# A change to a kernel

A Trainium2 kernel in raw Bass. Each change is traced through the code before it is run; then its result is given, and at the end why.

## The inputs

The reference program's inputs, by name, type and shape:

~~~text
L0_attn_x: float32 [8, 512, 512]
L0_attn_qkv_w: float32 [1536, 512]
L0_attn_qkv_norm_w: float32 [512]
L0_attn_proj_w: float32 [512, 512]
L0_attn_proj_norm_w: float32 [512]
L0_attn_norm_w: float32 [512]
L0_attn_s: float32 [16]
L0_ffn_W1: float32 [2048, 512]
L0_ffn_W2: float32 [512, 2048]
L0_ffn_W3: float32 [2048, 512]
~~~

## The kernel

This version passes the check below. Parts that the changes do not touch are left out, as marked.

~~~python
from contextlib import ExitStack
import numpy as np
import concourse.bass as bass
from concourse import mybir
ALU = mybir.AluOpType
ACT = mybir.ActivationFunctionType
AX = mybir.AxisListType
F32 = mybir.dt.float32
F16 = mybir.dt.float16
I32 = mybir.dt.int32
P = 128
EXPONENT = 0x7F800000
LN_EPS = 1e-5
RMS_EPS = float(np.finfo(np.float32).eps)
OUT_NORM_EPS = 1e-6
TINY = 1e-30
X_SCALE = 2.0 ** 11
W_SCALE = 2.0 ** 15
QKV_SCALE = 2.0 ** 6
SCORE_SCALE = 2.0 ** -20
def macaron_kernel(nc, x, qkv_w, qkv_norm_w, proj_w, proj_norm_w, norm_w, s, w1, w2, w3, out):
    B, T, D = x.shape
    H = w1.shape[0]
    HEADS = s.shape[0]
    HD = D // HEADS
    TT = T // P
    KT = D // P
    HT = H // P
    HG = P // HD
    GROUPS = HEADS // HG
    QKV_T = 3 * D // P
    PROJ_T = D // P
    QK_SCALE = float(HD) ** -0.5
    STAGES = 4
    FOURTHS = 4
    BUTTERFLIES = HT.bit_length() - 1
    assert (D, T, HG, QKV_T, PROJ_T, HT) == (512, 512, 4, 12, 4, 16)
    HID_SCALE = W_SCALE / D
    ctx = ExitStack()
    with ctx:
        def sb(name, shape, dt=F32):
            return ctx.enter_context(nc.sbuf_tensor(name, shape, dt))
        def sem(name):
            return ctx.enter_context(nc.semaphore(name))
# ... lines 45 to 50 left out
        xin = sb("xin", [P, TT, D])
        xt_whole = sb("xt", [P, KT * T])
# ... lines 53 to 64 left out
        at, offsets, start = {}, {}, 0
# ... lines 66 to 69 left out
        x1 = at["x1"].rearrange("p (t d) -> p t d", t=TT)
        x2 = at["x2"].rearrange("p (t d) -> p t d", t=TT)
        yt = at["yt"].bitcast(F16).rearrange("p (a k t) -> p a k t", a=2, k=KT)
        hid = at["hid"].bitcast(F16).rearrange("p (b a t) -> p b a t", b=2, a=2)
        gate, hfull, qdec, flow = at["gate"], at["hfull"], at["qdec"], at["flow"]
        BLOCKS = 3
# ... lines 76 to 83 left out
        parts_dram = nc.dram_tensor("parts_dram", [2, 2, P, 2, T], F16, kind="Internal").ap()
        x1_dram = nc.dram_tensor("x1_dram", [B, P, TT, D], F32, kind="Internal").ap()
        x2_dram = nc.dram_tensor("x2_dram", [B, P, TT, D], F32, kind="Internal").ap()
        hid_dram = nc.dram_tensor("hid_dram", [HT, P, 2, T], F16, kind="Internal").ap()
        norm_dram = nc.dram_tensor("norm_dram", [B, TT, P, 2 * D], F16, kind="Internal").ap()
        def as_rows(operand):
            whole = at["yt"] if operand is yt else xt_whole[:]
            return whole.rearrange("p (t d) -> p t d", t=TT)
        def values(buffer):
            return buffer.rearrange("p t d -> p (t d)").bitcast(F16).rearrange("p (t g a e) -> p t g a e", t=TT, g=GROUPS, a=2)
        state = at["state"].rearrange("p (c e) -> p c e", c=TT - 1)
        first = sizes["x1"] + sizes["hid"] + sizes["gate"] + sizes["hfull"]
        w2n = work[:, first:first + KT * H].rearrange("p (t h) -> p t h", t=KT)
        wst = work[:, first:first + 16 * D].rearrange("p (r d) -> p r d", r=16)
        w2c = [gate, hfull]
        early = w2t[:].rearrange("p a j d -> p (a j d)").bitcast(F32)
        n_stage = STAGES * 2 * D
        stage = early[:, 0:n_stage].rearrange("p (b m d) -> p b m d", b=STAGES, m=2)
        w2p = early[:, n_stage:n_stage + H]
        w2p_dve = early[:, 0:H]
        qst = early[:, n_stage + H:n_stage + H + 4 * D].rearrange("p (r d) -> p r d", r=4)
        x_next = mask[:].rearrange("p h t -> p (h t)").rearrange("p (t d) -> p t d", t=TT)
        w_parts = [q_parts[:], k_parts[:]] + [v.bitcast(F16).rearrange("p (a d) -> p a d", a=2)
# ... lines 107 to 136 left out
        half = sb("half", [P, 4])
        asum = sb("asum", [P, 16])
        asum_all = sb("asum_all", [P, 16])
        tiny = sb("tiny", [P, 16])
# ... lines 141 to 149 left out
        def bank(name):
            return ctx.enter_context(nc.psum_tensor(name, [P, 512], F32))
        g_bank, l_bank = bank("g_bank"), bank("l_bank")
        d_bank = [bank(f"d_bank{t}") for t in range(TT)]
        a_bank = [bank("a_bank0"), bank("a_bank1")]
        had_bank = [g_bank, l_bank]
        a_bank16 = [b[:].bitcast(F16).rearrange("p (a k t) -> p a k t", a=2, k=KT) for b in a_bank]
        x_loaded, y_stored = sem("x_loaded"), sem("y_stored")
        g_ready, l_ready, d_ready = sem("g_ready"), sem("l_ready"), sem("d_ready")
        d_step = sem("d_step")
        gate_ready, hfull_ready = sem("gate_ready"), sem("hfull_ready")
        hi_ready, lo_ready = sem("hi_ready"), sem("lo_ready")
        res_done = sem("res_done")
# ... lines 163 to 171 left out
        x1_stored, x2_stored, x2_back, x1_fetched = sem("x1_stored"), sem("x2_stored"), sem("x2_back"), sem("x1_fetched")
# ... lines 173 to 180 left out
        rows_loaded, x_next_loaded = sem("rows_loaded"), sem("x_next_loaded")
        w_loaded = [sem(f"w_loaded{b}") for b in range(STAGES)]
        w2_loaded = [sem(f"w2_loaded{t}") for t in range(KT)]
        qst_loaded = sem("qst_loaded")
        wst_loaded = [sem(f"wst_loaded{q}") for q in range(FOURTHS)]
        pool_const, dve_const, act_const = sem("pool_const"), sem("dve_const"), sem("act_const")
        pool_chain, dve_chain = sem("pool_chain"), sem("dve_chain")
        w_ss, w_sc = sem("w_ss"), sem("w_sc")
        w_hi, w_lo = sem("w_hi"), sem("w_lo")
        w_turned = [sem(f"w_turned{b}") for b in range(4)]
        w2_ss, w2_but, w2_but_dve, w2_tops, w2_all, w2_f = sem("w2_ss"), sem("w2_but"), sem("w2_but_dve"), sem("w2_tops"), sem("w2_all"), sem("w2_f")
        w2_had, w2_hi, w2_lo = sem("w2_had"), sem("w2_hi"), sem("w2_lo")
        q_sum, q_all, q_scales, q_scaled, q_tern = (sem("q_sum"), sem("q_all"), sem("q_scales"), sem("q_scaled"),
                                                    sem("q_tern"))
        decay_numbers, decay_rates, decay_exp = sem("decay_numbers"), sem("decay_rates"), sem("decay_exp")
        decay_top, decay_fit = sem("decay_top"), sem("decay_fit")
        ORDER = [("ffn1", 0), ("ffn1", 1), ("ffn1", 2), ("ffn1", 3), ("ffn2", 0), ("ffn1", 4), ("ffn2", 1), ("ffn2", 2),
                 ("ffn1", 5), ("ffn2", 3), ("ffn1", 6), ("ffn2", 4), ("ffn1", 7), ("ffn2", 5), ("ffn2", 6), ("ffn2", 7)]
        PER = 3 * HT
        def add(slots, at, steps):
            slots.setdefault(at, []).extend(steps)
        def feed_forward(n, slots):
            base = PER * (n - 2)
            which, batch = ORDER[n]
            steps = [("begin", n)]
            for j in range(HT):
                steps += [("gate", j)] + slots.get(base + 3 * j, []) + [("lin", j)] + slots.get(base + 3 * j + 1, [])
                if j:
                    steps += [("down", j - 1)]
                steps += [("low", j)] + slots.get(base + 3 * j + 2, [])
            if which == "ffn2":
                steps += [("back", batch)]
            return steps + [("down", HT - 1)] + [("resid", t) for t in range(TT)]
        def norm_steps(key):
            return ([[("stat", key)], [("prep", (key, 0))]]
                    + [[("split", (key, t - 1)), ("prep", (key, t))] for t in range(1, TT)] + [[("split", (key, TT - 1))]])
        def attention_slots():
            slots, taken = {}, {}
            def norm(at, key):
                for i, steps in enumerate(norm_steps(key)):
                    assert at + i not in taken, (key, at + i, taken[at + i])
                    taken[at + i] = key
                    add(slots, at + i, steps)
            for b in range(B):
                at = FIRST_NORM + PERIOD * b
                if b:
                    add(slots, at - 4, [("fetch", b)])
                norm(at, ("qkv", b))
                at += 14
                for g in range(GROUPS):
# ... lines 231 to 257 left out
        FIRST_NORM, PERIOD, GROUP_PERIOD = -13, 78, 12
        SCALED = [slice(0, 1), slice(1, 2)] + [slice(j, j + 2) for j in range(2, HT, 2)]
        def scaled(j):
            return 1 + next(n for n, js in enumerate(SCALED) if j < js.stop)
        def first_steps(slots):
# ... lines 263 to 265 left out
            steps += [("turn", (key, t)) for t in range(1, TT)] + [("wscale", 1), ("wprep", 2), ("wprep", 3)]
            steps += [("wsum", 2), ("wsum", 3), ("wscale", 2)]
            own = {}
            for i, part in enumerate(norm_steps(("ffn1", 1))):
                add(own, 10 + 2 * i, part)
            for j in range(HT):
                steps += [("gate", j)]
# ... lines 273 to 279 left out
                if j < HT - 4 and j % 2:
                    steps += [("wscale", (j + 5) // 2)]
                steps += [("low", j)] + own.get(2 * j + 1, [])
            steps += [("begin", 1), ("next_x", 2)]
            own = {}
            for q in range(2 * KT):
                add(own, 3 * q // 2, [("w2sum", q)])
            flies = [("fly", (t, st)) for t in range(KT - 1) for st in range(BUTTERFLIES)]
            for i, fly in enumerate(flies):
                add(own, i // 2, [fly])
            for st in range(BUTTERFLIES):
                add(own, 7 + 3 * st, [("dve_fly", (st, 0))])
                add(own, 8 + 3 * st, [("dve_fly", (st, 1))])
            for q, at in enumerate((6, 9, 18, 20)):
                add(own, at, [("qsum", q)])
            for i, part in enumerate(norm_steps(("ffn1", 2))):
                add(own, 19 + 2 * i, part)
            add(own, 22, [("wtop", 0)])
            add(own, 30, [("wfit", 0), ("qmean", 0)])
            for j in range(HT):
                steps += [("gate", j)] + own.get(2 * j, []) + [("lin", j)] + own.get(2 * j + 1, []) + [("low", j)]
            for j in range(HT + 1):
# ... lines 302 to 325 left out
        SAME_HOME = {9: 0, 10: 1, 11: 5, 12: 6, 13: 7, 14: 8, 15: 9}
        SLOTS = attention_slots()
        STEPS = first_steps(SLOTS)
        for n in range(2, 2 * B):
            STEPS += feed_forward(n, SLOTS)
        def bank_use(step, arg):
            if step in ("turn", "v"):
                return arg[1] % 2, 2
            if step == "proj":
                return arg[1] % 2, 1
            if step in ("w2turn", "qturn"):
                return arg % 2, 1
            if step == "pv":
                return (1, 1) if arg[2] == 0 else None
            return {"q": (0, 1), "k": (0, 1), "score": (0, 1), "kturn": (1, 1), "kv": (1, 1)}.get(step)
        USES, COPIED, NORM, LN_NORM, FETCHED, fills, copies, written = {}, {}, {}, {}, {}, [0, 0], [0, 0], 0
        for step, arg in STEPS:
# ... lines 343 to 360 left out
        def filled(step, arg):
            return USES[step, arg]
        def copied(step, arg, b):
            return COPIED[step, arg][b]
        def operand_of(n):
            return zt if n == 1 else yt if n % 2 else xt
        class FeedForward:
            def __init__(self, n):
                self.n, (self.which, self.batch), self.x = n, ORDER[n], operand_of(n)
        def norm_source(key):
            kind, b = key
            if kind == "ffn1":
                return {1: x_next, 2: x_next, 3: x1}.get(b, xin)
            return x1 if kind == "qkv" else x2
        def flips(key, t):
            return 16 * (2 * (NORM[key] - 1) + t // 2 + 1)
        def outputs_before(n):
            return sum(1 for which, _ in ORDER[:n] if which == "ffn2")
        def hidden(n, j):
            return first_hid[j] if n == 0 else hid[:, j % 2]
        block = ctx.enter_context(nc.Block())
        @block.sync
        def _(sp):
            def load_chunk(j):
                for m, mat in enumerate((w1, w3)):
                    sp.dma_start(stage[:, j % STAGES, m, :], mat[P * j:P * (j + 1), :]).then_inc(w_loaded[j % STAGES], 16)
            def quarter(q):
                src = qkv_w[q * D:(q + 1) * D, :] if q < 3 else proj_w
                return src.rearrange("(c p) d -> p c d", p=P)
            def load_quarter(q):
                for half in range(2):
                    rows_h = slice(2 * half, 2 * half + 2)
                    sp.dma_start(qst[:, rows_h, :], quarter(q)[:, rows_h, :]).then_inc(qst_loaded, 16)
            def load_w2(t, half):
                cols = slice(half * H // 2, (half + 1) * H // 2)
                sp.dma_start(w2n[:, t, cols], w2[P * t:P * (t + 1), cols]).then_inc(w2_loaded[t], 16)
            load_chunk(0)
            sp.dma_start(xin[:], x[0].rearrange("(t p) d -> p t d", p=P)).then_inc(x_loaded, 16)
            for j in range(1, STAGES):
                load_chunk(j)
            sp.dma_start(x_next, x[1].rearrange("(t p) d -> p t d", p=P)).then_inc(x_next_loaded, 16)
            x_tiles = x.rearrange("b (t p) d -> (b t) p d", p=P)
            out_tiles = out.rearrange("b (t p) d -> (b t) p d", p=P)
            def operand_free(n):
                if n >= 4:
                    sp.wait_ge(l_ready, HT * (n - 1))
                    if ORDER[n - 2][0] == "ffn2":
                        sp.wait_ge(y_stored, 16 * outputs_before(n - 1))
            for step, arg in STEPS:
                if step == "begin":
                    f = FeedForward(arg)
                    n = f.n
                elif step == "wprep":
                    c, m = divmod(arg, 2)
                    sp.wait_ge(w_lo, arg + 1)
                    sp.dma_start_transpose((w1t, w3t)[m][:, :, :, P * c:P * (c + 1)].rearrange("p a k h -> p (a k) h"),
                                           w_parts[arg % 4].rearrange("p a d -> p (a d)")).then_inc(w_turned[arg % 4], 16)
                    if m and c + STAGES < HT:
                        load_chunk(c + STAGES)
                    if m and 4 <= c < 12:
                        load_w2((c - 4) // 2, c % 2)
                    if arg == 2 * HT - 1:
                        load_quarter(0)
                        for dst, src in ((qnw_row, qkv_norm_w), (nw_row, norm_w), (pw_row, proj_norm_w), (s_row, s)):
                            sp.dma_start(dst[:], src.rearrange("(a n) -> a n", a=1).partition_broadcast(P)).then_inc(rows_loaded, 16)
                elif step == "next_x":
                    sp.wait_ge(ln_norm, TT * (NORM["ffn1", 1] + 1))
                    sp.dma_start(x_next, x[arg].rearrange("(t p) d -> p t d", p=P)).then_inc(x_next_loaded, 16)
                elif step == "qsum" and arg < FOURTHS - 1:
                    sp.wait_ge(q_sum, arg + 1)
                    load_quarter(arg + 1)
                elif step == "low" and n == 1:
                    sp.wait_ge(lo_ready, HT + arg + 1)
                    sp.dma_start(hid_dram[arg], spill[arg % 2]).then_inc(hid_stored[arg % 2], 16)
                elif step == "w2had" and arg == HT - 1:
# ... lines 436 to 438 left out
                    for q in range(FOURTHS):
                        sp.dma_start(wst[:, 4 * q:4 * q + 4, :], quarter(q)).then_inc(wst_loaded[q], 16)
                elif step == "reload":
                    j = arg
# ... lines 443 to 453 left out
                elif step == "resid" and f.which == "ffn1":
                    if arg == TT - 1:
                        sp.wait_ge(res_done, TT * (n + 1))
                        sp.dma_start(x1_dram[f.batch], x1).then_inc(x1_stored, 16)
                        if f.batch < B - 1:
                            sp.dma_start(xin[:], x_tiles[bass.ds((f.batch + 1) * TT, TT)].rearrange("t p d -> p t d")
                                         ).then_inc(x_loaded, 16)
                elif step == "resid" and f.batch == B - 1:
                    sp.wait_ge(res_done, TT * n + arg + 1)
                    sp.dma_start(out_tiles[f.batch * TT + arg], as_rows(f.x)[:, arg, :]).then_inc(y_stored, 16)
                elif step == "resid" and arg == TT - 1:
                    sp.wait_ge(res_done, TT * (n + 1))
                    sp.dma_start(out_tiles[bass.ds(f.batch * TT, TT)].rearrange("t p d -> p t d"), as_rows(f.x)).then_inc(y_stored, 16)
                elif step == "early":
                    sp.wait_ge(x1_stored, 16 * 2)
                    sp.dma_start(x1, x[arg].rearrange("(t p) d -> p t d", p=P)).then_inc(x_next_loaded, 16)
                elif step == "fetch":
                    sp.wait_ge(x1_stored, 16 * FETCHED[arg])
                    sp.wait_ge(ln_norm, TT * (NORM[("ffn1", 3) if arg == 1 else ("qkv", arg - 1)] + 1))
                    sp.dma_start(x1, x1_dram[arg]).then_inc(x1_fetched, 16)
                elif step == "keep":
                    for t in (TT - 2, TT - 1):
                        b, _ = filled("proj", (arg, t))
                        sp.wait_ge(a_free[b], copied("proj", (arg, t), b) + 1)
                    sp.dma_start(x2_dram[arg], x2).then_inc(x2_stored, 16)
                elif step == "back":
                    sp.wait_ge(l_ready, HT * (n + 1))
                    sp.wait_ge(x2_stored, 16 * (arg + 1))
                    sp.dma_start(as_rows(f.x), x2_dram[arg]).then_inc(x2_back, 16)
                elif step == "qlow":
                    ag = arg[0] * GROUPS + arg[1]
                    sp.wait_ge(q_lo, ag + 1)
# ... lines 486 to 488 left out
                elif step == "klow":
# ... lines 490 to 498 left out
                    for i, part in enumerate((0, 1, 0)):
                        sp.dma_start(qs[HD * i:HD * (i + 1)],
                                     parts_dram[ag % 2, 0, :, part].rearrange("(h p) t -> p h t", h=HG)).then_inc(q_moved, 16)
                    sp.wait_ge(k_stored, 16 * (ag + 1))
                    for i, part in enumerate((0, 0, 1)):
                        sp.dma_start(ks[HD * i:HD * (i + 1)],
                                     parts_dram[ag % 2, 1, :, part].rearrange("(h p) t -> p h t", h=HG)).then_inc(k_moved, 16)
                elif step == "split":
                    key, t = arg
# ... lines 508 to 524 left out
                    sp.wait_ge(flipped[t % 2], flips(("ffn2", batch), t))
# ... lines 526 to 531 left out
        def _(pool):
            chain = [0]
            def link(ins):
                chain[0] += 1
                ins.then_inc(pool_chain, 1)
                pool.wait_ge(pool_chain, chain[0])
# ... lines 538 to 544 left out
            for step, arg in STEPS:
# ... lines 546 to 551 left out
                elif step == "q":
# ... lines 553 to 556 left out
                    bank_q, _ = filled(step, arg)
                    pool.wait_ge(a_free[bank_q], copied(step, arg, bank_q) + 1)
                    nc.gpsimd.tensor_tensor(qdec.rearrange("p (c t) -> p c t", c=TT), qT[:].rearrange("p (c t) -> p c t", c=TT),
                                            lam_t[:, g:g + 1, :].to_broadcast([P, TT, P]), ALU.mult).then_inc(q_dec, 1)
                elif step == "fly":
                    t, st = arg
                    src, dst = (w2n[:, t, :], w2p) if st % 2 == 0 else (w2p, w2n[:, t, :])
                    if st == 0:
                        pool.wait_ge(w2_loaded[t], 32)
                        if t:
                            pool.wait_ge(w2_but, t)
                    elif st == 1:
                        pool.wait_ge(w2_ss, 4 * (t + 1))
                    a = src.rearrange("p (a c m) -> p a c m", c=2, m=P << st)
                    b = dst.rearrange("p (a c m) -> p a c m", c=2, m=P << st)
# ... lines 572 to 575 left out
                    else:
                        ins.then_inc(w2_but, 1)
                elif step == "wtop":
                    pool.wait_ge(w2_tops, 1)
                    nc.gpsimd.partition_all_reduce(top_all[:], tops[:], P, bass.bass_isa.ReduceOp.max).then_inc(w2_all, 1)
                elif step == "qmean":
                    pool.wait_ge(q_sum, FOURTHS)
                    nc.gpsimd.partition_all_reduce(asum_all[:], asum[:], P, bass.bass_isa.ReduceOp.add).then_inc(q_all, 1)
                elif step == "decay":
                    pool.wait_ge(w_ss, 2 * HT)
                    pool.wait_ge(w2_ss, 4 * KT)
                    nc.gpsimd.iota(junk[:, 0:P], [[1, P]], base=0, channel_multiplier=-1,
                                   allow_small_or_imprecise_dtypes=True).then_inc(decay_numbers, 1)
                    nc.gpsimd.iota(junk[:, P:2 * P], [[1, P]], base=0, channel_multiplier=0,
                                   allow_small_or_imprecise_dtypes=True).then_inc(decay_numbers, 1)
                    nc.gpsimd.iota(tiny[:, 0:1], [[0, 1]], base=P, channel_multiplier=-1,
                                   allow_small_or_imprecise_dtypes=True).then_inc(decay_numbers, 1)
                    pool.wait_ge(decay_exp, 1)
                    nc.gpsimd.affine_select(out=mask[:], in_=mask[:], pattern=[[0, HEADS], [1, P]], compare_op=ALU.is_ge,
                                            fill=0.0, base=0, channel_multiplier=-1).then_inc(decay_exp, 1)
        @block.scalar
        def _(act):
            act.wait_ge(pool_const, 1)
            nc.scalar.copy(ident16[:], ident[:]).then_inc(act_const, 1)
            act.wait_ge(dve_const, 1)
            squares = [(act_const, 1)]
            def sum_squares(v, out, done):
                act.wait_ge(*squares[-1])
                nc.scalar.activation(junk[:], v, ACT.Square, accum_out=out).then_inc(done, 1)
                squares.append((done, 1 + sum(1 for d, _ in squares if d is done)))
            for step, arg in STEPS:
                if step == "begin":
                    n = arg
                elif step == "wsum":
                    j = arg
                    act.wait_ge(w_loaded[j % STAGES], 32 * (j // STAGES + 1))
                    for m in range(2):
                        sum_squares(stage[:, j % STAGES, m, :], row_ss[:, j, m:m + 1], w_ss)
                elif step == "w2sum":
                    t, part = divmod(arg, 2)
                    act.wait_ge(w2_loaded[t], 32)
                    for q in (2 * part, 2 * part + 1):
                        sum_squares(w2n[:, t, D * q:D * (q + 1)], ss2[:, t, q:q + 1], w2_ss)
# ... lines 619 to 752 left out
        def _(dve):
            chain = [0]
            def link(ins):
                chain[0] += 1
                ins.then_inc(dve_chain, 1)
                dve.wait_ge(dve_chain, chain[0])
            def power(out, in_, flip):
                if flip:
                    return nc.vector.tensor_scalar(out.bitcast(I32), in_.bitcast(I32), EXPONENT, EXPONENT,
                                                   ALU.bitwise_and, ALU.bitwise_xor)
                return nc.vector.tensor_scalar(out.bitcast(I32), in_.bitcast(I32), EXPONENT, None, ALU.bitwise_and)
            def inverse_norm(out, ss):
                link(nc.vector.tensor_scalar(out.bitcast(I32), ss.bitcast(I32), 24, None, ALU.logical_shift_right))
                return nc.vector.tensor_scalar(out.bitcast(I32), out.bitcast(I32), -float(1 << 23), float(189 << 23),
                                               ALU.mult, ALU.add)
# ... lines 768 to 780 left out
            for step, arg in STEPS:
# ... lines 782 to 794 left out
                elif step == "wprep":
                    j, m = divmod(arg, 2)
                    dve.wait_ge(w_hi, arg + 1)
                    parts = w_parts[arg % 4]
                    nc.vector.scalar_tensor_tensor(out=parts[:, 1, :], in0=stage[:, j % STAGES, m, :], scalar=row_sc[:, j, m:m + 1],
                                                   in1=parts[:, 0, :], op0=ALU.mult, op1=ALU.subtract).then_inc(w_lo, 1)
                elif step == "dve_fly":
                    st, second = arg
                    t = KT - 1
                    src, dst = (w2n[:, t, :], w2p_dve) if st % 2 == 0 else (w2p_dve, w2n[:, t, :])
                    if st == 0 and not second:
                        dve.wait_ge(w2_loaded[t], 32)
                        dve.wait_ge(w_turned[3], 16 * 2 * HT // 4)
                    elif st == 1 and not second:
                        dve.wait_ge(w2_ss, 4 * KT)
                    a = src.rearrange("p (a c m) -> p a c m", c=2, m=P << st)
                    b = dst.rearrange("p (a c m) -> p a c m", c=2, m=P << st)
                    link(nc.vector.tensor_tensor(b[:, :, second, :], a[:, :, 0, :], a[:, :, 1, :], (ALU.add, ALU.subtract)[second]))
                    if st == BUTTERFLIES - 1 and second:
                        nc.vector.memset(tiny[:, 15:16], 0.0).then_inc(w2_but_dve, 1)
                elif step == "wtop":
                    dve.wait_ge(w_sc, len(SCALED))
                    link(nc.vector.tensor_tensor(f2[:], rows[:, 1, :, 0], rows[:, 1, :, 1], ALU.mult))
                    nc.vector.tensor_reduce(tops[:, 0:1], f2[:], AX.X, ALU.max)
                    dve.wait_ge(w2_ss, 4 * KT)
                    link(nc.vector.tensor_reduce(tiny[:, 11:11 + KT], ss2[:], AX.X, ALU.add))
                    nc.vector.tensor_reduce(tops[:, 1:2], tiny[:, 11:11 + KT], AX.X, ALU.max).then_inc(w2_tops, 1)
                elif step == "wfit":
                    dve.wait_ge(w2_all, 1)
                    link(inverse_norm(tiny[:, 5:6], top_all[:, 1:2]))
                    link(power(tiny[:, 4:5], top_all[:, 0:1], True))
                    link(nc.vector.tensor_tensor(tiny[:, 5:6], tiny[:, 5:6], tiny[:, 4:5], ALU.mult))
                    link(nc.vector.tensor_scalar(tiny[:, 5:6], tiny[:, 5:6], 2.0 * HID_SCALE / 2.0 ** 6 * W_SCALE, None, ALU.mult))
                    nc.vector.tensor_scalar(f2[:], f2[:], tiny[:, 5:6], 0.25 / HID_SCALE, ALU.mult, ALU.mult).then_inc(w2_f, 1)
                    link(nc.vector.reciprocal(ffn_unscale[:], tiny[:, 5:6]))
                    link(nc.vector.tensor_scalar(ffn_unscale[:], ffn_unscale[:], 0.5 / float(np.sqrt(H)), None, ALU.mult))
                elif step == "w2had":
                    j = arg
                    dve.wait_ge(w2_hi, j + 1)
                    nc.vector.scalar_tensor_tensor(out=w2t[:, 1, j, :], in0=had_bank[j % 2][:], scalar=f2[:, j:j + 1],
                                                   in1=w2t[:, 0, j, :], op0=ALU.mult, op1=ALU.subtract).then_inc(w2_lo, 1)
                elif step == "decay":
                    dve.wait_ge(rows_loaded, 16 * 4)
# ... lines 838 to 855 left out
                elif step == "fit":
# ... lines 857 to 867 left out
                    link(nc.vector.tensor_scalar(o_scale[:], o_scale[:], tiny[:, 8:9], tiny[:, 8:9], ALU.mult, ALU.mult))
                    nc.vector.tensor_scalar(o_scale[:], o_scale[:], tiny[:, 8:9], None, ALU.mult).then_inc(q_scales, 1)
                elif step == "qprep":
                    if arg:
                        b, fill = filled("qturn", arg - 1)
                        dve.wait_ge(a_ready[b], fill)
                    else:
                        dve.wait_ge(flipped[0], flips(("ffn1", 2), 2))
                    for r in (2 * arg, 2 * arg + 1):
                        dve.wait_ge(q_scaled, r + 1)
                        signs, negative = tern[:, r % 2, 0, :], tern[:, r % 2, 1, :]
                        link(nc.vector.tensor_scalar(negative, wst[:, r, :], -0.5, None, ALU.is_lt))
                        nc.vector.scalar_tensor_tensor(out=signs, in0=wst[:, r, :], scalar=0.5, in1=negative, op0=ALU.is_gt,
                                                       op1=ALU.subtract).then_inc(q_tern, 1)
                elif step == "qsum":
                    dve.wait_ge(qst_loaded, 32 * (arg + 1))
                    nc.vector.tensor_reduce(asum[:, 4 * arg:4 * arg + 4], qst, AX.X, ALU.add,
                                            apply_absolute_value=True).then_inc(q_sum, 1)
                elif step == "qmean":
                    dve.wait_ge(q_all, 1)
# ... lines 888 to 890 left out
                    link(nc.vector.tensor_scalar(tiny[:, 4:5], tiny[:, 4:5], 1.0 / (D * D), 1e-5, ALU.mult, ALU.max))
                    nc.vector.reciprocal(tiny[:, 6:8], tiny[:, 3:5]).then_inc(q_scales, 1)
                elif step == "lin":
                    j = arg
                    dve.wait_ge(l_ready, n * HT + (j + 1))
                    dve.wait_ge(gate_ready, n * HT + (j + 1))
                    if n or j:
# ... lines 898 to 900 left out
                elif step == "low":
                    j = arg
                    dve.wait_ge(hi_ready, n * HT + (j + 1))
                    parts = spill[j % 2] if n == 1 else hidden(n, j)
                    nc.vector.tensor_tensor(parts[:, 1, :], hfull, parts[:, 0, :], ALU.subtract).then_inc(lo_ready, 1)
                elif step == "resid":
                    t = arg
                    src, dst = (xin, x1) if f.which == "ffn1" else (as_rows(f.x), as_rows(f.x))
                    dve.wait_ge(d_ready, n * TT + (t + 1))
                    if t == 0:
                        if f.which == "ffn1":
                            dve.wait_ge(x_loaded, 16 * (f.batch + 1))
                            if f.batch:
                                dve.wait_ge(x1_stored, 16 * f.batch)
                        else:
                            dve.wait_ge(x2_back, 16 * (f.batch + 1))
                    nc.vector.scalar_tensor_tensor(out=dst[:, t, :], in0=d_bank[t][:], scalar=ffn_unscale[:],
                                                   in1=src[:, t, :], op0=ALU.mult, op1=ALU.add).then_inc(res_done, 1)
                elif step == "stat" and arg[0] != "o":
                    m, m_ln, (kind, batch) = NORM[arg], LN_NORM[arg], arg
                    src = norm_source(arg)
                    if kind == "ffn1":
                        if 1 <= batch < 4:
                            dve.wait_ge(x_next_loaded, 16 * batch)
                        else:
                            dve.wait_ge(x_loaded, 16 * (batch + 1))
                    elif kind == "qkv":
                        if batch:
                            dve.wait_ge(x1_fetched, 16 * batch)
                        else:
                            dve.wait_ge(res_done, TT)
                    else:
                        for t in (TT - 2, TT - 1):
                            b, _ = filled("proj", (batch, t))
                            dve.wait_ge(a_free[b], copied("proj", (batch, t), b) + 1)
                    for t in range(TT):
                        nc.vector.bn_stats(stat[:, t, :], src[:, t, :]).then_inc(ln_stats, 1)
                    dve.wait_ge(ln_stats, TT * (m_ln + 1))
                    even, odd = stat[:, 0:TT, 1], stat[:, 0:TT, 4]
                    nc.vector.tensor_tensor(mean[:], even, odd, ALU.add).then_inc(ln_small, 1)
                    nc.vector.tensor_tensor(ms[:, 0, 0:TT], even, odd, ALU.subtract).then_inc(ln_small, 1)
                    nc.vector.tensor_tensor(ms[:, 1, 0:TT], stat[:, 0:TT, 2], stat[:, 0:TT, 5], ALU.add).then_inc(ln_small, 1)
                    base = 5 * m_ln
                    dve.wait_ge(ln_small, base + 2)
                    nc.vector.tensor_tensor(ms[:, 0, 0:TT], ms[:, 0, 0:TT], ms[:, 0, 0:TT], ALU.mult).then_inc(ln_small, 1)
                    nc.vector.tensor_scalar(mean[:], mean[:], 0.5, None, ALU.mult)
                    dve.wait_ge(ln_small, base + 4)
                    nc.vector.scalar_tensor_tensor(out=ms[:, 0, 0:TT], in0=ms[:, 0, 0:TT], scalar=D / 4.0,
                                                   in1=ms[:, 1, 0:TT], op0=ALU.mult, op1=ALU.add).then_inc(ln_small, 1)
                    dve.wait_ge(ln_small, base + 5)
                    if m:
                        dve.wait_ge(ln_rstd, m)
# ... lines 953 to 1091 left out
        def _(pe):
            pe.wait_ge(pool_const, 1)
            pe.wait_ge(act_const, 1)
            def take(step, arg):
                b, _ = USES[step, arg]
                free = copied(step, arg, b)
                if free:
                    pe.wait_ge(a_free[b], free)
                return b
            for step, arg in STEPS:
# ... lines 1102 to 1104 left out
                elif step == "w2turn":
                    j = arg
                    b = take(step, arg)
                    pe.wait_ge(w2_but, KT - 1)
                    pe.wait_ge(w2_but_dve, 1)
                    for t in range(KT):
                        ins = nc.tensor.transpose(a_bank[b][:, P * t:P * (t + 1)], w2n[:, t, P * j:P * (j + 1)], ident[:])
                    ins.then_inc(a_ready[b], 1)
# ... lines 1113 to 1122 left out
                elif step in ("gate", "lin"):
# ... lines 1124 to 1126 left out
                    if step == "gate" and j == 0:
                        if n == 0:
                            for t in (2, 3):
                                pe.wait_ge(a_free[t % 2], copied("turn", (("ffn1", 0), t), t % 2) + 2)
                        elif f.which == "ffn2":
                            pe.wait_ge(flipped2[f.batch % 2], 16 * TT * (f.batch // 2 + 1))
                        else:
                            for t in (2, 3):
                                pe.wait_ge(flipped[t % 2], flips(("ffn1", f.batch), t))
# ... lines 1136 to 1258 left out
_INS = ["L0_attn_x", "L0_attn_qkv_w", "L0_attn_qkv_norm_w", "L0_attn_proj_w", "L0_attn_proj_norm_w", "L0_attn_norm_w",
        "L0_attn_s", "L0_ffn_W1", "L0_ffn_W2", "L0_ffn_W3"]
def kernel(**inputs):
# ... lines 1262 to 1267 left out
    for name in _INS:
        a = _np.ascontiguousarray(inputs[name])
        arrays[f"in_{name}_dram"] = a
        args.append(nc.dram_tensor(f"in_{name}_dram", a.shape, _mybir.dt.from_np(a.dtype), kind="ExternalInput").ap())
    args.append(nc.dram_tensor("out_0_dram", inputs["L0_attn_x"].shape, _mybir.dt.float32, kind="ExternalOutput").ap())
# ... lines 1273 to 1275 left out
~~~

## The check

Each version is built for the chip and then run in the instruction-level simulator with its race detector on. The run must end, and the outputs must be finite and agree with the reference within bounds. A version can fail by a data race, a semaphore race, a deadlock, NaN or inf, wrong values, a read of memory that it has not written, or a refusal by the build. The simulator fills memory that was never written with NaN and refuses most reads of bytes that still belong to an earlier tile.

## Change 1, to the kernel above

~~~diff
--- before.py
+++ after.py
@@ -86,8 +86,10 @@
         x2_dram = nc.dram_tensor("x2_dram", [B, P, TT, D], F32, kind="Internal").ap()
         hid_dram = nc.dram_tensor("hid_dram", [HT, P, 2, T], F16, kind="Internal").ap()
         norm_dram = nc.dram_tensor("norm_dram", [B, TT, P, 2 * D], F16, kind="Internal").ap()
-        def as_rows(operand):
-            whole = at["yt"] if operand is yt else xt_whole[:]
+        def rows_of(f):
+            if f.n == 2 * B - 1:
+                return x1
+            whole = at["yt"] if f.x is yt else xt_whole[:]
             return whole.rearrange("p (t d) -> p t d", t=TT)
         def values(buffer):
             return buffer.rearrange("p t d -> p (t d)").bitcast(F16).rearrange("p (t g a e) -> p t g a e", t=TT, g=GROUPS, a=2)
@@ -100,7 +102,6 @@
         n_stage = STAGES * 2 * D
         stage = early[:, 0:n_stage].rearrange("p (b m d) -> p b m d", b=STAGES, m=2)
         w2p = early[:, n_stage:n_stage + H]
-        w2p_dve = early[:, 0:H]
         qst = early[:, n_stage + H:n_stage + H + 4 * D].rearrange("p (r d) -> p r d", r=4)
         x_next = mask[:].rearrange("p h t -> p (h t)").rearrange("p (t d) -> p t d", t=TT)
         w_parts = [q_parts[:], k_parts[:]] + [v.bitcast(F16).rearrange("p (a d) -> p a d", a=2)
@@ -154,6 +155,7 @@
         a_bank = [bank("a_bank0"), bank("a_bank1")]
         had_bank = [g_bank, l_bank]
         a_bank16 = [b[:].bitcast(F16).rearrange("p (a k t) -> p a k t", a=2, k=KT) for b in a_bank]
+        x_first = [sem(f"x_first{t}") for t in range(TT)]
         x_loaded, y_stored = sem("x_loaded"), sem("y_stored")
         g_ready, l_ready, d_ready = sem("g_ready"), sem("l_ready"), sem("d_ready")
         d_step = sem("d_step")
@@ -181,14 +183,14 @@
         rows_loaded, x_next_loaded = sem("rows_loaded"), sem("x_next_loaded")
         w_loaded = [sem(f"w_loaded{b}") for b in range(STAGES)]
         w2_loaded = [sem(f"w2_loaded{t}") for t in range(KT)]
-        qst_loaded = sem("qst_loaded")
+        qst_loaded = [sem("qst_loaded0"), sem("qst_loaded1")]
         wst_loaded = [sem(f"wst_loaded{q}") for q in range(FOURTHS)]
         pool_const, dve_const, act_const = sem("pool_const"), sem("dve_const"), sem("act_const")
         pool_chain, dve_chain = sem("pool_chain"), sem("dve_chain")
         w_ss, w_sc = sem("w_ss"), sem("w_sc")
         w_hi, w_lo = sem("w_hi"), sem("w_lo")
         w_turned = [sem(f"w_turned{b}") for b in range(4)]
-        w2_ss, w2_but, w2_but_dve, w2_tops, w2_all, w2_f = sem("w2_ss"), sem("w2_but"), sem("w2_but_dve"), sem("w2_tops"), sem("w2_all"), sem("w2_f")
+        w2_ss, w2_but, w2_tops, w2_all, w2_f = sem("w2_ss"), sem("w2_but"), sem("w2_tops"), sem("w2_all"), sem("w2_f")
         w2_had, w2_hi, w2_lo = sem("w2_had"), sem("w2_hi"), sem("w2_lo")
         q_sum, q_all, q_scales, q_scaled, q_tern = (sem("q_sum"), sem("q_all"), sem("q_scales"), sem("q_scaled"),
                                                     sem("q_tern"))
@@ -202,15 +204,23 @@
         def feed_forward(n, slots):
             base = PER * (n - 2)
             which, batch = ORDER[n]
+            finish = [("resid", t) for t in range(TT)]
             steps = [("begin", n)]
             for j in range(HT):
                 steps += [("gate", j)] + slots.get(base + 3 * j, []) + [("lin", j)] + slots.get(base + 3 * j + 1, [])
                 if j:
-                    steps += [("down", j - 1)]
-                steps += [("low", j)] + slots.get(base + 3 * j + 2, [])
-            if which == "ffn2":
-                steps += [("back", batch)]
-            return steps + [("down", HT - 1)] + [("resid", t) for t in range(TT)]
+                    steps += [("down", j - 1), ("low", j)]
+                elif n > 2:
+                    steps += [("begin", n - 1), ("down", HT - 1), ("begin", n), ("low", 0)]
+                    steps += [("begin", n - 1)] + finish + [("begin", n)]
+                else:
+                    steps += [("low", 0)]
+                steps += slots.get(base + 3 * j + 2, [])
+                if n == 2 * B - 1 and j == 3:
+                    steps += [("back", batch)]
+            if n == 2 * B - 1:
+                return steps + [("down", HT - 1)] + finish
+            return steps + ([("back", batch)] if which == "ffn2" else [])
         def norm_steps(key):
             return ([[("stat", key)], [("prep", (key, 0))]]
                     + [[("split", (key, t - 1)), ("prep", (key, t))] for t in range(1, TT)] + [[("split", (key, TT - 1))]])
@@ -223,8 +233,8 @@
                     add(slots, at + i, steps)
             for b in range(B):
                 at = FIRST_NORM + PERIOD * b
-                if b:
-                    add(slots, at - 4, [("fetch", b)])
+                if 0 < b < B - 1:
+                    add(slots, at - 11, [("fetch", b)])
                 norm(at, ("qkv", b))
                 at += 14
                 for g in range(GROUPS):
@@ -266,6 +276,7 @@
             steps += [("turn", (key, t)) for t in range(1, TT)] + [("wscale", 1), ("wprep", 2), ("wprep", 3)]
             steps += [("wsum", 2), ("wsum", 3), ("wscale", 2)]
             own = {}
+            flies = [("fly", (t, st)) for t in range(KT) for st in range(BUTTERFLIES)]
             for i, part in enumerate(norm_steps(("ffn1", 1))):
                 add(own, 10 + 2 * i, part)
             for j in range(HT):
@@ -280,22 +291,20 @@
                 if j < HT - 4 and j % 2:
                     steps += [("wscale", (j + 5) // 2)]
                 steps += [("low", j)] + own.get(2 * j + 1, [])
+                if j >= HT - 2:
+                    steps += [("w2sum", j - (HT - 2)), flies[j - (HT - 2)]]
             steps += [("begin", 1), ("next_x", 2)]
             own = {}
-            for q in range(2 * KT):
-                add(own, 3 * q // 2, [("w2sum", q)])
-            flies = [("fly", (t, st)) for t in range(KT - 1) for st in range(BUTTERFLIES)]
-            for i, fly in enumerate(flies):
-                add(own, i // 2, [fly])
-            for st in range(BUTTERFLIES):
-                add(own, 7 + 3 * st, [("dve_fly", (st, 0))])
-                add(own, 8 + 3 * st, [("dve_fly", (st, 1))])
-            for q, at in enumerate((6, 9, 18, 20)):
-                add(own, at, [("qsum", q)])
+            for q in range(2, 2 * KT):
+                add(own, (4, 4, 9, 9, 16, 16)[q - 2] + q % 2, [("w2sum", q)])
+            for i, fly in enumerate(flies[2:]):
+                add(own, 2 * i, [fly])
+            for q in range(2 * FOURTHS):
+                add(own, 3 + 2 * q, [("qsum", (q // 2, q % 2))])
             for i, part in enumerate(norm_steps(("ffn1", 2))):
-                add(own, 19 + 2 * i, part)
-            add(own, 22, [("wtop", 0)])
-            add(own, 30, [("wfit", 0), ("qmean", 0)])
+                add(own, 18 + 2 * i, part)
+            add(own, 29, [("wtop", 0)])
+            add(own, 31, [("wfit", 0), ("qmean", 0)])
             for j in range(HT):
                 steps += [("gate", j)] + own.get(2 * j, []) + [("lin", j)] + own.get(2 * j + 1, []) + [("low", j)]
             for j in range(HT + 1):
@@ -390,12 +399,14 @@
             def load_quarter(q):
                 for half in range(2):
                     rows_h = slice(2 * half, 2 * half + 2)
-                    sp.dma_start(qst[:, rows_h, :], quarter(q)[:, rows_h, :]).then_inc(qst_loaded, 16)
+                    if q:
+                        sp.wait_ge(q_sum, 2 * q - 1 + half)
+                    sp.dma_start(qst[:, rows_h, :], quarter(q)[:, rows_h, :]).then_inc(qst_loaded[half], 16)
             def load_w2(t, half):
                 cols = slice(half * H // 2, (half + 1) * H // 2)
                 sp.dma_start(w2n[:, t, cols], w2[P * t:P * (t + 1), cols]).then_inc(w2_loaded[t], 16)
-            load_chunk(0)
-            sp.dma_start(xin[:], x[0].rearrange("(t p) d -> p t d", p=P)).then_inc(x_loaded, 16)
+            for t in range(TT):
+                sp.dma_start(xin[:, t, :], x[0, P * t:P * (t + 1), :]).then_inc(x_first[t], 16)
             for j in range(1, STAGES):
                 load_chunk(j)
             sp.dma_start(x_next, x[1].rearrange("(t p) d -> p t d", p=P)).then_inc(x_next_loaded, 16)
@@ -417,18 +428,22 @@
                                            w_parts[arg % 4].rearrange("p a d -> p (a d)")).then_inc(w_turned[arg % 4], 16)
                     if m and c + STAGES < HT:
                         load_chunk(c + STAGES)
-                    if m and 4 <= c < 12:
-                        load_w2((c - 4) // 2, c % 2)
+                    if m and c in (12, 13):
+                        load_w2(0, c % 2)
                     if arg == 2 * HT - 1:
+                        load_w2(1, 0)
+                        load_w2(1, 1)
                         load_quarter(0)
                         for dst, src in ((qnw_row, qkv_norm_w), (nw_row, norm_w), (pw_row, proj_norm_w), (s_row, s)):
                             sp.dma_start(dst[:], src.rearrange("(a n) -> a n", a=1).partition_broadcast(P)).then_inc(rows_loaded, 16)
                 elif step == "next_x":
                     sp.wait_ge(ln_norm, TT * (NORM["ffn1", 1] + 1))
                     sp.dma_start(x_next, x[arg].rearrange("(t p) d -> p t d", p=P)).then_inc(x_next_loaded, 16)
-                elif step == "qsum" and arg < FOURTHS - 1:
-                    sp.wait_ge(q_sum, arg + 1)
-                    load_quarter(arg + 1)
+                elif step == "qsum" and arg[1] and arg[0] < FOURTHS - 1:
+                    load_quarter(arg[0] + 1)
+                elif step == "w2sum" and arg in (2, 4):
+                    load_w2(1 + arg // 2, 0)
+                    load_w2(1 + arg // 2, 1)
                 elif step == "low" and n == 1:
                     sp.wait_ge(lo_ready, HT + arg + 1)
                     sp.dma_start(hid_dram[arg], spill[arg % 2]).then_inc(hid_stored[arg % 2], 16)
@@ -460,10 +475,10 @@
                                          ).then_inc(x_loaded, 16)
                 elif step == "resid" and f.batch == B - 1:
                     sp.wait_ge(res_done, TT * n + arg + 1)
-                    sp.dma_start(out_tiles[f.batch * TT + arg], as_rows(f.x)[:, arg, :]).then_inc(y_stored, 16)
+                    sp.dma_start(out_tiles[f.batch * TT + arg], rows_of(f)[:, arg, :]).then_inc(y_stored, 16)
                 elif step == "resid" and arg == TT - 1:
                     sp.wait_ge(res_done, TT * (n + 1))
-                    sp.dma_start(out_tiles[bass.ds(f.batch * TT, TT)].rearrange("t p d -> p t d"), as_rows(f.x)).then_inc(y_stored, 16)
+                    sp.dma_start(out_tiles[bass.ds(f.batch * TT, TT)].rearrange("t p d -> p t d"), rows_of(f)).then_inc(y_stored, 16)
                 elif step == "early":
                     sp.wait_ge(x1_stored, 16 * 2)
                     sp.dma_start(x1, x[arg].rearrange("(t p) d -> p t d", p=P)).then_inc(x_next_loaded, 16)
@@ -477,9 +492,10 @@
                         sp.wait_ge(a_free[b], copied("proj", (arg, t), b) + 1)
                     sp.dma_start(x2_dram[arg], x2).then_inc(x2_stored, 16)
                 elif step == "back":
-                    sp.wait_ge(l_ready, HT * (n + 1))
+                    if n < 2 * B - 1:
+                        sp.wait_ge(l_ready, HT * (n + 1))
                     sp.wait_ge(x2_stored, 16 * (arg + 1))
-                    sp.dma_start(as_rows(f.x), x2_dram[arg]).then_inc(x2_back, 16)
+                    sp.dma_start(rows_of(f), x2_dram[arg]).then_inc(x2_back, 16)
                 elif step == "qlow":
                     ag = arg[0] * GROUPS + arg[1]
                     sp.wait_ge(q_lo, ag + 1)
@@ -579,7 +595,7 @@
                     pool.wait_ge(w2_tops, 1)
                     nc.gpsimd.partition_all_reduce(top_all[:], tops[:], P, bass.bass_isa.ReduceOp.max).then_inc(w2_all, 1)
                 elif step == "qmean":
-                    pool.wait_ge(q_sum, FOURTHS)
+                    pool.wait_ge(q_sum, 2 * FOURTHS)
                     nc.gpsimd.partition_all_reduce(asum_all[:], asum[:], P, bass.bass_isa.ReduceOp.add).then_inc(q_all, 1)
                 elif step == "decay":
                     pool.wait_ge(w_ss, 2 * HT)
@@ -595,6 +611,8 @@
                                             fill=0.0, base=0, channel_multiplier=-1).then_inc(decay_exp, 1)
         @block.scalar
         def _(act):
+            for m, mat in enumerate((w1, w3)):
+                nc.scalar.dma_start(stage[:, 0, m, :], mat[0:P, :]).then_inc(w_loaded[0], 16)
             act.wait_ge(pool_const, 1)
             nc.scalar.copy(ident16[:], ident[:]).then_inc(act_const, 1)
             act.wait_ge(dve_const, 1)
@@ -798,20 +816,6 @@
                     parts = w_parts[arg % 4]
                     nc.vector.scalar_tensor_tensor(out=parts[:, 1, :], in0=stage[:, j % STAGES, m, :], scalar=row_sc[:, j, m:m + 1],
                                                    in1=parts[:, 0, :], op0=ALU.mult, op1=ALU.subtract).then_inc(w_lo, 1)
-                elif step == "dve_fly":
-                    st, second = arg
-                    t = KT - 1
-                    src, dst = (w2n[:, t, :], w2p_dve) if st % 2 == 0 else (w2p_dve, w2n[:, t, :])
-                    if st == 0 and not second:
-                        dve.wait_ge(w2_loaded[t], 32)
-                        dve.wait_ge(w_turned[3], 16 * 2 * HT // 4)
-                    elif st == 1 and not second:
-                        dve.wait_ge(w2_ss, 4 * KT)
-                    a = src.rearrange("p (a c m) -> p a c m", c=2, m=P << st)
-                    b = dst.rearrange("p (a c m) -> p a c m", c=2, m=P << st)
-                    link(nc.vector.tensor_tensor(b[:, :, second, :], a[:, :, 0, :], a[:, :, 1, :], (ALU.add, ALU.subtract)[second]))
-                    if st == BUTTERFLIES - 1 and second:
-                        nc.vector.memset(tiny[:, 15:16], 0.0).then_inc(w2_but_dve, 1)
                 elif step == "wtop":
                     dve.wait_ge(w_sc, len(SCALED))
                     link(nc.vector.tensor_tensor(f2[:], rows[:, 1, :, 0], rows[:, 1, :, 1], ALU.mult))
@@ -880,8 +884,9 @@
                         nc.vector.scalar_tensor_tensor(out=signs, in0=wst[:, r, :], scalar=0.5, in1=negative, op0=ALU.is_gt,
                                                        op1=ALU.subtract).then_inc(q_tern, 1)
                 elif step == "qsum":
-                    dve.wait_ge(qst_loaded, 32 * (arg + 1))
-                    nc.vector.tensor_reduce(asum[:, 4 * arg:4 * arg + 4], qst, AX.X, ALU.add,
+                    q, part = arg
+                    dve.wait_ge(qst_loaded[part], 16 * (q + 1))
+                    nc.vector.tensor_reduce(asum[:, 4 * q + 2 * part:4 * q + 2 * part + 2], qst[:, 2 * part:2 * part + 2, :], AX.X, ALU.add,
                                             apply_absolute_value=True).then_inc(q_sum, 1)
                 elif step == "qmean":
                     dve.wait_ge(q_all, 1)
@@ -905,12 +910,12 @@
                     nc.vector.tensor_tensor(parts[:, 1, :], hfull, parts[:, 0, :], ALU.subtract).then_inc(lo_ready, 1)
                 elif step == "resid":
                     t = arg
-                    src, dst = (xin, x1) if f.which == "ffn1" else (as_rows(f.x), as_rows(f.x))
+                    src, dst = (xin, x1) if f.which == "ffn1" else (rows_of(f), rows_of(f))
                     dve.wait_ge(d_ready, n * TT + (t + 1))
                     if t == 0:
                         if f.which == "ffn1":
-                            dve.wait_ge(x_loaded, 16 * (f.batch + 1))
                             if f.batch:
+                                dve.wait_ge(x_loaded, 16 * f.batch)
                                 dve.wait_ge(x1_stored, 16 * f.batch)
                         else:
                             dve.wait_ge(x2_back, 16 * (f.batch + 1))
@@ -923,17 +928,20 @@
                         if 1 <= batch < 4:
                             dve.wait_ge(x_next_loaded, 16 * batch)
                         else:
-                            dve.wait_ge(x_loaded, 16 * (batch + 1))
+                            if batch:
+                                dve.wait_ge(x_loaded, 16 * batch)
                     elif kind == "qkv":
-                        if batch:
+                        if 0 < batch < B - 1:
                             dve.wait_ge(x1_fetched, 16 * batch)
                         else:
-                            dve.wait_ge(res_done, TT)
+                            dve.wait_ge(res_done, TT * (ORDER.index(("ffn1", batch)) + 1))
                     else:
                         for t in (TT - 2, TT - 1):
                             b, _ = filled("proj", (batch, t))
                             dve.wait_ge(a_free[b], copied("proj", (batch, t), b) + 1)
                     for t in range(TT):
+                        if m == 0:
+                            dve.wait_ge(x_first[t], 16)
                         nc.vector.bn_stats(stat[:, t, :], src[:, t, :]).then_inc(ln_stats, 1)
                     dve.wait_ge(ln_stats, TT * (m_ln + 1))
                     even, odd = stat[:, 0:TT, 1], stat[:, 0:TT, 4]
@@ -1105,8 +1113,7 @@
                 elif step == "w2turn":
                     j = arg
                     b = take(step, arg)
-                    pe.wait_ge(w2_but, KT - 1)
-                    pe.wait_ge(w2_but_dve, 1)
+                    pe.wait_ge(w2_but, KT)
                     for t in range(KT):
                         ins = nc.tensor.transpose(a_bank[b][:, P * t:P * (t + 1)], w2n[:, t, P * j:P * (j + 1)], ident[:])
                     ins.then_inc(a_ready[b], 1)
~~~

### Trace

1. The hunks in order.
 - `as_rows` becomes `rows_of(f)`; n = 15 (2*B-1, B = 8) uses `x1`.
 - `w2p_dve` goes. `x_first[t]` is new, and `qst_loaded` becomes two semaphores. `w2_but_dve` goes.
 - `feed_forward`: `down 15` and `resid` of n-1 move into j = 0 of n. `back` moves to the end of n, or to j = 3 for n = 15.
 - `fetch` moves to `at - 11` and is skipped for b = 7.
 - `first_steps`: all 16 flies go to Pool, with new slots for w2sum, qsum, norm, wtop and wfit.
 - SP: half-quarter loads, four `x_first` loads, later `load_w2`, and `back` without `l_ready` at n = 15.
 - Scalar queue: chunk 0 of `stage`. DVE: `dve_fly` removed, qsum in halves, `x_loaded` counts one lower, qkv 7 waits on `res_done`. PE: `w2_but >= KT`.

2. Is chunk 0 safe on another queue? Both scalar DMAs increment `w_loaded[0]`, and ACT waits for 32. `load_chunk(4)` reuses slot 0 after `w_lo >= 2`, which follows the reads of chunk 0. The two rounds never overlap on that semaphore.

3. Does `x_first` cover the first reads of `xin`? With m == 0, `bn_stats` of tile t waits for `x_first[t] >= 16`, one DMA per semaphore. `x_loaded` now starts with batch 1, loaded after batch 0's resid, so batch b gives 16*b. That matches both DVE waits, and batch 0's resid follows DVE's own four waits.

4. Quarter sums. qsum (q, part) brings `q_sum` to 2q+part+1. The reload of half h of q waits for 2q-1+h: q = 1 gives 1 and 2; q = 3 gives 5 and 6. Each is exactly the sum that read that half. `qst_loaded[part]` reaches 16*(q+1) with one DMA in flight. Columns 4q+2part to +2 cover 0..15, and Pool waits for 8. The reduce input is [P, 2, 512] and its output [P, 2]: legal.

5. Butterflies. BUTTERFLIES = 4, so flies 0 and 1 run at j = 14 and 15 of n = 0; the other 14 sit at own slots 0, 2, ..., 26.
 - t = 0: the load issues at c = 12, 13. fly (0,1) needs `w2_ss >= 4`, supplied by w2sum 0 and 1 just ahead.
 - t = 1: the load issues at wprep 31. fly (1,1) at slot 6 needs 8, and w2sum 2 and 3 are at 4 and 5.
 - t = 2: loaded at slot 4, w2sum at 9 and 10, fly (2,1) at 14.
 - t = 3: loaded at slot 9, w2sum at 16 and 17, fly (3,1) at 22.
 Pool reuses `w2p` after `w2_but >= t`. PE waits for 4. No cycle appears.

6. Does the removed DVE block take a needed wait? It carried `w_turned[3]`, `w2_loaded[3]` and `w2_ss`. Its target `early[0:H]` is no longer written there, wtop keeps `w2_ss >= 16`, and `w2p` is at floats 4096..6143, outside `stage` (0..4095) and `qst` (6144..8191). Nothing printed needs those waits.

7. Deferred finish. For n = 3: gate 0, lin 0, begin 2, down 15, begin 3, low 0, begin 2, resid 0..3, begin 3, and down 0 only at j = 1. So `d_bank` of n = 2 is drained in program order before n = 3 fills it. down 15 reads `hid[:, 1]`, low 0 writes `hid[:, 0]`. A middle trip, n = 8, is the same; n = 15 finishes n = 14 at j = 0 and itself at the end. The bodies of `down`, and the slots that load the ffn2 operands, are left out.

8. Can a resid overwrite `x1` between a fetch and its norm? Fetch b is at 78b-24 and the norm ends at 78b-8. ffn1 resids from n = 2 on fall near 49, 97, 193, 337, 433 and 529. Windows are 54-70, 132-148, 210-226, 288-304, 366-382 and 444-460: none is hit. x1_dram[6] is written from 433, before the fetch at 444. For b = 7 the resid at 529 precedes the norm at 533, and the stat waits for `res_done >= 4*13`. That explains the dropped fetch.

9. Which waits left with fetch 7? It held `sp.wait_ge(x1_stored, 16 * FETCHED[arg])`. The earlier order put the resid of n = 12 before slot 528 and the fetch at 529, so by position that count stood for all 8 stores, 128; the counting lines are left out. The store itself remains: at the last resid of n = 12, `sp.dma_start(x1_dram[f.batch], x1).then_inc(x1_stored, 16)`. It is a DMA read of all of `x1`.

10. What next writes `x1`? `back` 7 at n = 15, j = 3: `sp.dma_start(rows_of(f), x2_dram[arg])`, now into `x1`. The `l_ready` wait is skipped, leaving `x2_stored >= 128`. That orders it behind the compute reads of `x1` that lead to x2. The other `x1_stored` waits printed are `early` at 32, fetches up to b = 6, and DVE's `16 * f.batch`, at most 112. No printed wait covers the eighth increment.

11. Could queue order close it? The store and `back` are both on SP, with `keep` 7 between them. The Trainium skill (DMA: Bandwidth & Descriptors) says an engine's semaphore increment is a strongly ordered write, landing after that engine's earlier writes. So on silicon, where both DMAs use 16 engines, `x2_stored` at 128 suggests the store is over. The same page says completion is not FIFO per issuing engine, and names the DMA's own completion semaphore as the order an author has. By semaphore edges, the read of `x1` and the write of `x1` are unordered. A detector that follows each DMA's own semaphore reports this; one that models strong ordering may not.

12. The remaining `back`: `x2_back` counts do not mix, since SP waits for `res_done` of n = 14 before issuing `back` 7. DVE resid 15 waits for 128, then writes `x1` in place. Output stores wait for `res_done` per tile.

13. Weighing. Counts, slots and bytes of the start-up rework close. The one opening is the lost `x1_stored` wait: the batch 7 store reads `x1` while `back` 7 may write it, ordered only by an indirect property of DMA engines. If the detector flags it, it does so on every schedule. The forecast is a data race on `x1`, with real doubt because of that indirect order and the long gap between the two transfers.

Verdict before the run: it fails with a data race (chance of passing: 45 in 100).

### Result

The version passed the check. It also gave the right result on a Trainium2 chip.

## Why change 1 passed

A near version failed with a semaphore race:

~~~text
SemaphoreRace: DVE (I-5093) waits for semaphore $184 qst_loaded >= 16, which can be met by SP (I-163) (incremented it to 16) and also by SP (I-164) (incremented it to 32): on hardware the wait may pass after either.
~~~

From that version to this one:

~~~diff
--- before.py
+++ after.py
@@ -184,5 +184,5 @@
         w_loaded = [sem(f"w_loaded{b}") for b in range(STAGES)]
         w2_loaded = [sem(f"w2_loaded{t}") for t in range(KT)]
-        qst_loaded = sem("qst_loaded")
+        qst_loaded = [sem("qst_loaded0"), sem("qst_loaded1")]
         wst_loaded = [sem(f"wst_loaded{q}") for q in range(FOURTHS)]
         pool_const, dve_const, act_const = sem("pool_const"), sem("dve_const"), sem("act_const")
@@ -402,5 +402,5 @@
                     if q:
                         sp.wait_ge(q_sum, 2 * q - 1 + half)
-                    sp.dma_start(qst[:, rows_h, :], quarter(q)[:, rows_h, :]).then_inc(qst_loaded, 16)
+                    sp.dma_start(qst[:, rows_h, :], quarter(q)[:, rows_h, :]).then_inc(qst_loaded[half], 16)
             def load_w2(t, half):
                 cols = slice(half * H // 2, (half + 1) * H // 2)
@@ -886,5 +886,5 @@
                 elif step == "qsum":
                     q, part = arg
-                    dve.wait_ge(qst_loaded, 32 * q + 16 * (part + 1))
+                    dve.wait_ge(qst_loaded[part], 16 * (q + 1))
                     nc.vector.tensor_reduce(asum[:, 4 * q + 2 * part:4 * q + 2 * part + 2], qst[:, 2 * part:2 * part + 2, :], AX.X, ALU.add,
                                             apply_absolute_value=True).then_inc(q_sum, 1)
~~~

The easiest place to break was the half-quarter load. `load_quarter(0)` starts two DMAs back to back, and `qsum` now reads each half alone. What keeps it right is one semaphore per half: `.then_inc(qst_loaded[half], 16)` with `dve.wait_ge(qst_loaded[part], 16 * (q + 1))`. Before a half is reloaded, `sp.wait_ge(q_sum, 2 * q - 1 + half)` (1 and 2 for q = 1, 5 and 6 for q = 3) requires the sum that read it. So each semaphore has one DMA in flight, and its next full value names that DMA alone.

The near version put both halves on a single `qst_loaded`. For q = 0, part = 0 its wait `32 * q + 16 * (part + 1)` is 16. The message says SP I-163 or I-164 can meet that, so DVE I-5093 could sum a half not yet landed. The rule comes from the message. The Trainium skill (DMA: Bandwidth & Descriptors) gives the chip's side: engines finish independently, and two in-flight DMAs on one semaphore can fill the count with mixed increments. The near version on a chip: not run.

The trace in hindsight. Steps 11 and 13 led the forecast astray. Steps 9 and 10 read the code correctly: the fetch 7 wait is gone, and no printed wait covers the eighth `x1_stored` increment. Steps 11 and 13 took that for an open race between the batch 7 store and `back` 7. Step 11 had the closing argument but left it at "suggests". `x1_dram[f.batch]` and `x2_dram[arg]` are both stored from SP with 128 partitions outermost, so each uses 16 engines. By the skill page each strongly ordered increment lands after that engine's earlier writes. `sp.wait_ge(x2_stored, 16 * (arg + 1))`, which is 128 for batch 7, therefore implies on the chip that the store has finished reading `x1`. Whether the simulator passed it for that reason is not shown; its pass does not settle the chip. Step 11 also said that a detector which follows each DMA's own semaphore reports this; nothing printed supports that for the detector in use, and the run reported no race. Step 13 then let doubt about the detector choose the forecast of a data race, which was false.

Step 4 was right: "with one DMA in flight" per `qst_loaded[part]` is the reason that matters. The slot counts in steps 5 and 8 recount correctly. The passing version does have the arrangement that step 10 named.

To carry over. When a load is split so that its parts are consumed separately, check that each increment a wait does not count is ordered after that wait or after the increments it counts. Where a direct wait is dropped, carry any indirect order through engine counts and queue before calling it a race.
